# Re-laying the PSUM banks of the fused scatter pass: source rows, degree counts and the adjacency-count accumulator

A Trainium2 kernel in raw Bass, reviewed for correctness before it was run.

## The reference

~~~python
import numpy as np
import jax
import jax.numpy as jnp
def _softmax(x, axis=-1):
    return jax.nn.softmax(x, axis=axis)
def _gelu(x):
    return jax.nn.gelu(x, approximate=True)
def _silu(x):
    return jax.nn.silu(x)
def _sigmoid(x):
    return jax.nn.sigmoid(x)
def _layernorm(x, axis=-1, eps=1e-05):
    m = jnp.mean(x, axis=axis, keepdims=True)
    v = jnp.var(x, axis=axis, keepdims=True)
    return (x - m) / jnp.sqrt(v + eps)
def _scatter_add(tgt, idx, src, axis=0):
    return tgt.at[idx].add(src)
def _segment_sum(src, seg, n):
    return jax.ops.segment_sum(src, seg, n)
kernel_name = 'mk_gnn_resnorm_d4_gnn_r16_f752ca'
def setup_inputs(seed: int=0):
    np.random.seed(seed)
    _w = jnp.asarray
    def _rec_inputs():
        import jax
        import jax.numpy as jnp
        _gk = jax.random.key(seed)
        x = -0.0002117 + 1 * jax.random.normal(jax.random.fold_in(_gk, 1), (6250, 256), jnp.float32)
        src = jax.random.randint(jax.random.fold_in(_gk, 2), (100000,), 0, 6250, jnp.int32)
        dst = jnp.minimum((6250 * jax.random.uniform(jax.random.fold_in(_gk, 3), (100000,)) ** 2.0).astype(jnp.int32), 99999)
        _o = jnp.argsort(dst, stable=True)
        src = src[_o]
        dst = dst[_o]
        edge_weight = jax.random.uniform(jax.random.fold_in(_gk, 13), (100000,), jnp.float32, 0.0, 1)
        return (x, src, dst, edge_weight)
    x, src, dst, edge_weight = _rec_inputs()
    def _L0_gnn_setup():
        import jax, jax.numpy as jnp
        import numpy as np
        N_NODES = 6250
        N_EDGES = 200000
        D_IN = 256
        D_OUT = 256
        key = jax.random.key(seed)
        k1, k2, k3, k4, k5 = jax.random.split(key, 5)
        x = jax.random.normal(k1, (N_NODES, D_IN), dtype=jnp.float32)
        edge_row = jax.random.randint(k2, (N_EDGES,), 0, N_NODES, dtype=jnp.int32)
        edge_col = jax.random.randint(k3, (N_EDGES,), 0, N_NODES, dtype=jnp.int32)
        edge_val = jax.random.uniform(k4, (N_EDGES,), dtype=jnp.float32)
        bound = 1.0 / np.sqrt(D_IN)
        W = jax.random.uniform(k5, (D_OUT, D_IN), dtype=jnp.float32, minval=-bound, maxval=bound)
        return {'x': x, 'edge_row': edge_row, 'edge_col': edge_col, 'edge_val': edge_val, 'W': W}
    _L0_gnn_all = _L0_gnn_setup()
    _L0_gnn_in = {k: v for k, v in _L0_gnn_all.items() if k in ('W',)}
    del _L0_gnn_all
    def _L1_gnn_setup():
        import jax, jax.numpy as jnp
        import numpy as np
        N_NODES = 6250
        BN_EPS = 1e-05
        def gcn_conv(x, src, dst, W, b, n):
            h = x @ W
            loop = jnp.arange(n, dtype=src.dtype)
            s = jnp.concatenate([src, loop])
            d = jnp.concatenate([dst, loop])
            deg = jax.ops.segment_sum(jnp.ones(s.shape, h.dtype), d, num_segments=n)
            dinv = jnp.where(deg > 0, jax.lax.rsqrt(jnp.maximum(deg, 1.0)), 0.0)
            norm = dinv[s] * dinv[d]
            msg = h[s] * norm[:, None]
            out = jax.ops.segment_sum(msg, d, num_segments=n)
            return out + b
        def batch_norm(x, gamma, beta):
            mean = jnp.mean(x, axis=0)
            var = jnp.mean(jnp.square(x - mean), axis=0)
            return (x - mean) * jax.lax.rsqrt(var + BN_EPS) * gamma + beta
        key = jax.random.key(seed)
        ks = jax.random.split(key, 10)
        d0, d1, d2 = (256, 128, 64)
        d_cat = d0 + d1 + d2
        inp = {'node_features': jax.random.normal(ks[0], (N_NODES, d0), jnp.float32), 'edge_idx': jax.random.randint(ks[1], (2, 100000), 0, N_NODES, jnp.int64), 'W1': jax.random.normal(ks[2], (d0, d1), jnp.float32) * (1.0 / np.sqrt(d0)), 'b1': jnp.zeros((d1,), jnp.float32), 'g1': jnp.ones((d1,), jnp.float32), 'be1': jnp.zeros((d1,), jnp.float32), 'W2': jax.random.normal(ks[3], (d1, d2), jnp.float32) * (1.0 / np.sqrt(d1)), 'b2': jnp.zeros((d2,), jnp.float32), 'g2': jnp.ones((d2,), jnp.float32), 'be2': jnp.zeros((d2,), jnp.float32), 'Wfc': jax.random.normal(ks[4], (d_cat, d0), jnp.float32) * (1.0 / np.sqrt(d_cat)), 'bfc': jnp.zeros((d0,), jnp.float32)}
        return inp
    _L1_gnn_all = _L1_gnn_setup()
    _L1_gnn_in = {k: v for k, v in _L1_gnn_all.items() if k in ('W1', 'b1', 'g1', 'be1', 'W2', 'b2', 'g2', 'be2', 'Wfc', 'bfc')}
    del _L1_gnn_all
    def _L2_gnn_setup():
        import jax, jax.numpy as jnp
        import numpy as np
        N = 6250
        D_IN = 256
        D_OUT = 256
        E = 200000
        key = jax.random.key(seed)
        ks = jax.random.split(key, 9)
        x = jax.random.normal(ks[0], (N, D_IN), dtype=jnp.float32)
        edge_src = jax.random.randint(ks[1], (E,), 0, N, dtype=jnp.int32)
        edge_dst = jax.random.randint(ks[2], (E,), 0, N, dtype=jnp.int32)
        edge_weight = jax.random.uniform(ks[3], (E,), dtype=jnp.float32)
        eps = jnp.zeros((1,), dtype=jnp.float32)
        lim1 = 1.0 / np.sqrt(D_IN)
        w1 = jax.random.uniform(ks[4], (D_IN, D_OUT), minval=-lim1, maxval=lim1, dtype=jnp.float32)
        b1 = jax.random.uniform(ks[5], (D_OUT,), minval=-lim1, maxval=lim1, dtype=jnp.float32)
        lim2 = 1.0 / np.sqrt(D_OUT)
        w2 = jax.random.uniform(ks[6], (D_OUT, D_OUT), minval=-lim2, maxval=lim2, dtype=jnp.float32)
        b2 = jax.random.uniform(ks[7], (D_OUT,), minval=-lim2, maxval=lim2, dtype=jnp.float32)
        return {'x': x, 'edge_src': edge_src, 'edge_dst': edge_dst, 'edge_weight': edge_weight, 'eps': eps, 'w1': w1, 'b1': b1, 'w2': w2, 'b2': b2}
    _L2_gnn_all = _L2_gnn_setup()
    _L2_gnn_in = {k: v for k, v in _L2_gnn_all.items() if k in ('eps', 'w1', 'b1', 'w2', 'b2')}
    del _L2_gnn_all
    def _L3_gnn_setup():
        import jax, jax.numpy as jnp
        import numpy as np
        N_NODES = 3125
        N_EDGES = 312500
        WIDTH = 256
        LN_EPS = 1e-05
        def gcn_conv(x, edge_index, W, b):
            n = x.shape[0]
            loops = jnp.arange(n, dtype=edge_index.dtype)
            src = jnp.concatenate([edge_index[0], loops])
            dst = jnp.concatenate([edge_index[1], loops])
            deg = jax.ops.segment_sum(jnp.ones_like(dst, dtype=x.dtype), dst, num_segments=n)
            dinv = jnp.where(deg > 0, jax.lax.rsqrt(deg), 0.0)
            norm = dinv[src] * dinv[dst]
            h = x @ W.T
            msgs = norm[:, None] * h[src]
            out = jax.ops.segment_sum(msgs, dst, num_segments=n)
            return out + b
        def layer_norm(x, gamma, beta):
            mu = jnp.mean(x, axis=-1, keepdims=True)
            var = jnp.mean(jnp.square(x - mu), axis=-1, keepdims=True)
            return (x - mu) * jax.lax.rsqrt(var + LN_EPS) * gamma + beta
        key = jax.random.key(seed)
        k1, k2, k3, k4 = jax.random.split(key, 4)
        x = jax.random.normal(k1, (N_NODES, WIDTH), dtype=jnp.float32)
        edge_index = jax.random.randint(k2, (2, N_EDGES), 0, N_NODES, dtype=jnp.int64)
        W = jax.random.normal(k3, (WIDTH, WIDTH), dtype=jnp.float32) / np.sqrt(WIDTH)
        b = jax.random.normal(k4, (WIDTH,), dtype=jnp.float32) * 0.01
        gamma = jnp.ones((WIDTH,), dtype=jnp.float32)
        beta = jnp.zeros((WIDTH,), dtype=jnp.float32)
        return {'x': x, 'edge_index': edge_index, 'W': W, 'b': b, 'gamma': gamma, 'beta': beta}
    _L3_gnn_all = _L3_gnn_setup()
    _L3_gnn_in = {k: v for k, v in _L3_gnn_all.items() if k in ('W', 'b', 'gamma', 'beta')}
    del _L3_gnn_all
    return {'x': x, 'src': src, 'dst': dst, 'edge_weight': edge_weight, 'L0_gnn_W': _L0_gnn_in['W'], 'L1_gnn_W1': _L1_gnn_in['W1'], 'L1_gnn_b1': _L1_gnn_in['b1'], 'L1_gnn_g1': _L1_gnn_in['g1'], 'L1_gnn_be1': _L1_gnn_in['be1'], 'L1_gnn_W2': _L1_gnn_in['W2'], 'L1_gnn_b2': _L1_gnn_in['b2'], 'L1_gnn_g2': _L1_gnn_in['g2'], 'L1_gnn_be2': _L1_gnn_in['be2'], 'L1_gnn_Wfc': _L1_gnn_in['Wfc'], 'L1_gnn_bfc': _L1_gnn_in['bfc'], 'L2_gnn_eps': _L2_gnn_in['eps'], 'L2_gnn_w1': _L2_gnn_in['w1'], 'L2_gnn_b1': _L2_gnn_in['b1'], 'L2_gnn_w2': _L2_gnn_in['w2'], 'L2_gnn_b2': _L2_gnn_in['b2'], 'L3_gnn_W': _L3_gnn_in['W'], 'L3_gnn_b': _L3_gnn_in['b'], 'L3_gnn_gamma': _L3_gnn_in['gamma'], 'L3_gnn_beta': _L3_gnn_in['beta']}
def reference(x, src, dst, edge_weight, L0_gnn_W, L1_gnn_W1, L1_gnn_b1, L1_gnn_g1, L1_gnn_be1, L1_gnn_W2, L1_gnn_b2, L1_gnn_g2, L1_gnn_be2, L1_gnn_Wfc, L1_gnn_bfc, L2_gnn_eps, L2_gnn_w1, L2_gnn_b1, L2_gnn_w2, L2_gnn_b2, L3_gnn_W, L3_gnn_b, L3_gnn_gamma, L3_gnn_beta):
    import jax
    import jax.numpy as jnp
    def _L0_gnn_ref(x, edge_row, edge_col, edge_val, W):
        import jax, jax.numpy as jnp
        import numpy as np
        N_NODES = 6250
        N_EDGES = 200000
        D_IN = 256
        D_OUT = 256
        msgs = edge_val[:, None] * x[edge_col]
        agg = jax.ops.segment_sum(msgs, edge_row, num_segments=N_NODES)
        return agg @ W.T
    def _L1_gnn_ref(node_features, edge_idx, W1, b1, g1, be1, W2, b2, g2, be2, Wfc, bfc):
        import jax, jax.numpy as jnp
        import numpy as np
        N_NODES = 6250
        BN_EPS = 1e-05
        def gcn_conv(x, src, dst, W, b, n):
            h = x @ W
            loop = jnp.arange(n, dtype=src.dtype)
            s = jnp.concatenate([src, loop])
            d = jnp.concatenate([dst, loop])
            deg = jax.ops.segment_sum(jnp.ones(s.shape, h.dtype), d, num_segments=n)
            dinv = jnp.where(deg > 0, jax.lax.rsqrt(jnp.maximum(deg, 1.0)), 0.0)
            norm = dinv[s] * dinv[d]
            msg = h[s] * norm[:, None]
            out = jax.ops.segment_sum(msg, d, num_segments=n)
            return out + b
        def batch_norm(x, gamma, beta):
            mean = jnp.mean(x, axis=0)
            var = jnp.mean(jnp.square(x - mean), axis=0)
            return (x - mean) * jax.lax.rsqrt(var + BN_EPS) * gamma + beta
        n = node_features.shape[0]
        src, dst = (edge_idx[0], edge_idx[1])
        feats = [node_features]
        x = node_features
        x = gcn_conv(x, src, dst, W1, b1, n)
        x = jax.nn.relu(batch_norm(x, g1, be1))
        feats.append(x)
        x = gcn_conv(x, src, dst, W2, b2, n)
        x = jax.nn.relu(batch_norm(x, g2, be2))
        feats.append(x)
        cat = jnp.concatenate(feats, axis=1)
        return jax.nn.relu(cat @ Wfc + bfc)
    def _L2_gnn_ref(x, edge_src, edge_dst, edge_weight, eps, w1, b1, w2, b2):
        import jax, jax.numpy as jnp
        import numpy as np
        N = 6250
        D_IN = 256
        D_OUT = 256
        E = 200000
        msgs = edge_weight[:, None] * x[edge_src]
        agg = jax.ops.segment_sum(msgs, edge_dst, num_segments=N)
        h = (1.0 + eps[0]) * x + agg
        h = jax.nn.relu(h @ w1 + b1)
        return h @ w2 + b2
    def _L3_gnn_ref(x, edge_index, W, b, gamma, beta):
        import jax, jax.numpy as jnp
        import numpy as np
        N_NODES = 3125
        N_EDGES = 312500
        WIDTH = 256
        LN_EPS = 1e-05
        def gcn_conv(x, edge_index, W, b):
            n = x.shape[0]
            loops = jnp.arange(n, dtype=edge_index.dtype)
            src = jnp.concatenate([edge_index[0], loops])
            dst = jnp.concatenate([edge_index[1], loops])
            deg = jax.ops.segment_sum(jnp.ones_like(dst, dtype=x.dtype), dst, num_segments=n)
            dinv = jnp.where(deg > 0, jax.lax.rsqrt(deg), 0.0)
            norm = dinv[src] * dinv[dst]
            h = x @ W.T
            msgs = norm[:, None] * h[src]
            out = jax.ops.segment_sum(msgs, dst, num_segments=n)
            return out + b
        def layer_norm(x, gamma, beta):
            mu = jnp.mean(x, axis=-1, keepdims=True)
            var = jnp.mean(jnp.square(x - mu), axis=-1, keepdims=True)
            return (x - mu) * jax.lax.rsqrt(var + LN_EPS) * gamma + beta
        h = gcn_conv(x, edge_index, W, b)
        h = layer_norm(h, gamma, beta)
        h = jax.nn.relu(h)
        return h
    edge_index = jnp.stack([src, dst])
    x = _layernorm(x + _L0_gnn_ref(x, src, dst, edge_weight, L0_gnn_W), axis=-1)
    x = _layernorm(x + _L1_gnn_ref(x, edge_index, L1_gnn_W1, L1_gnn_b1, L1_gnn_g1, L1_gnn_be1, L1_gnn_W2, L1_gnn_b2, L1_gnn_g2, L1_gnn_be2, L1_gnn_Wfc, L1_gnn_bfc), axis=-1)
    x = _layernorm(x + _L2_gnn_ref(x, src, dst, edge_weight, L2_gnn_eps, L2_gnn_w1, L2_gnn_b1, L2_gnn_w2, L2_gnn_b2), axis=-1)
    x = _layernorm(x + _L3_gnn_ref(x, edge_index, L3_gnn_W, L3_gnn_b, L3_gnn_gamma, L3_gnn_beta), axis=-1)
    return x
_drawn_inputs = setup_inputs
def setup_inputs(seed=0):
    import zlib
    import numpy as np
    out = dict(_drawn_inputs(seed))
    spreads = {'L1_gnn_b1': (0.0, 0.8),
     'L1_gnn_g1': (1.0, 0.2),
     'L1_gnn_be1': (0.0, 0.1),
     'L1_gnn_b2': (0.0, 0.8),
     'L1_gnn_g2': (1.0, 0.2),
     'L1_gnn_be2': (0.0, 0.329),
     'L1_gnn_bfc': (0.0, 0.1),
     'L3_gnn_gamma': (1.0, 0.2),
     'L3_gnn_beta': (0.0, 0.1)}
    factors = {'L2_gnn_b1': 3.635, 'L3_gnn_b': 4.552}
    for name, (base, spread) in spreads.items():
        noise = np.random.default_rng([zlib.crc32(name.encode()), seed]).standard_normal(out[name].shape)
        drawn = base * np.exp(spread * noise) if base else spread * noise
        out[name] = jnp.asarray(drawn.astype(out[name].dtype))
    for name, factor in factors.items():
        out[name] = (out[name] * factor).astype(out[name].dtype)
    return out
~~~

## The kernel before

This version failed with a data race:

~~~text
PsumBankConflict: PSUM bank conflict (core 0): DVE READ(PSA) and the earlier PE WRITE(PSA) both use PSUM bank 6, partitions 0-31, and nothing orders them: the earlier instruction is PE instruction #60 and engine DVE is only synchronized with PE instructions through #56. Two engines may not access one 2048-byte PSUM bank within the same 32-partition quadrant at the same time, reads included and whether or not their bytes overlap (here partitions 0-127 on PE and 0-127 on DVE): the bank is one single-ported RAM per partition and the hardware does not arbitrate. On trn2 the NEFF runs to completion and NRT reports TRAINIUM_NC_ERROR_TYPE_PSUM_COLLISION (NRT_EXEC_COMPLETED_WITH_ERR, code 1004), a colliding read can return corrupted data and a colliding Activation or DVE write is mostly dropped; measured for every pairing of a PE write, an Activation read or write and a DVE read or write in one block, clean across quadrants and across banks. Order the two with a semaphore wait, or put them on different banks. (neuron-cc's scheduler fences such pairs, in a pass concourse does not run; Tile serializes the accesses to each PSUM bank.)
Prior Instruction I-2078 :  PE Matmult out=[dt.float32@PSA_set+3072:[[4096, 128], [1, 128]]] in=[dt.bfloat16@big_set+9984:[[37888, 128], [1, 128]], dt.bfloat16@onesb_set:[[128, 128], [1, 128]]] start_tensor_calc=False stop_tensor_calc=True tile_size=(128, 128) tile_position=(0, 0) 
[cut]
~~~

Parts that the change does not touch are left out, as marked.

~~~python
import math
import concourse.bass as bass
from concourse import mybir
F32 = mybir.dt.float32
BF16 = mybir.dt.bfloat16
F16 = mybir.dt.float16
I32 = mybir.dt.int32
ALU = mybir.AluOpType
ACT = mybir.ActivationFunctionType
AX = mybir.AxisListType
ET = mybir.EngineType
N = 6250
E = 100000
D = 256
NT = 49
NC = 782
CG = 4
NG = 196
W = 128
AW = 6400
LAST = 6272
RING = 4
EARLY = 6
SRING = 3
AR = N + 128
EPS = 1e-5
ZR0 = 14
ZR = ZR0 + RING * CG
LOADREGS = 14
SPAN = 116
US = 16
UC = NT * US
NWIN = 28
WRING = 4
OHRING = 8
LEAD = 6
def window_bounds():
    b, last = [0], 0.0
    for w in range(1, NWIN + 1):
        c = E / 128 * math.sqrt((last + SPAN) / N)
        step = 4 if w % 4 == 0 else 2 if c < 282 else 1
        b.append(int(c // step) * step)
        last = N * (b[-1] * 128 / E) ** 2
    return b
BND = window_bounds()
TWO = BND[8]
HOT = BND[NWIN]
UNITS = [(c, 2) for c in range(0, TWO, 2)] + [(c, 1) for c in range(TWO, HOT)]
NU = len(UNITS)
WINDOW = [next(w for w in range(NWIN) if c < BND[w + 1]) for c, _ in UNITS]
# ... lines 51 to 58 left out
STEP = unit_steps()
# ... lines 60 to 71 left out
class Count:
    def __init__(self, nc, name):
        self.sem = nc.alloc_semaphore(name)
# ... lines 75 to 88 left out
def build(nc, a, out):
    v, sc, pe, pool, sp = nc.vector, nc.scalar, nc.tensor, nc.gpsimd, nc.sync
    def sb(name, shape, dt=F32):
        return nc.alloc_sbuf_tensor(name, shape, dt)
# ... lines 93 to 99 left out
    Z = rows_buf[:, 0:ZR0, :]
    G = rows_buf[:, ZR0:ZR, :].rearrange("p (r c) d -> p r c d", c=CG)
    S = sb("S", [128, SRING, CG, W])
    rb = rows_buf[:, :, :].rearrange("p r d -> p (r d)")
    S16 = S[:, :, :, :].rearrange("p r j w -> p (r j w)").bitcast(BF16)
    OH = S16[:, 0:SRING * CG * W].rearrange("p (r j w) -> p r j w", r=SRING, j=CG)
    TB = S16[:, 0:4 * 3 * D].rearrange("p (r n) -> p r n", r=4)
    idx = sb("idx", [128, NG * CG], I32)
    early = big[:, 0:2 * LAST]
    key = early[:, 5568:5568 + HOT]
    srcm = early[:, 6352:6352 + HOT]
    iotak = early[:, 7136:7136 + UC // 2].bitcast(F16)
    ohk = early[:, 7528:7528 + OHRING * UC // 2].bitcast(BF16).rearrange("p (r n) -> p r n", r=OHRING)
    ohs = early[:, 10664:10664 + OHRING * 64].bitcast(BF16).rearrange("p (r n) -> p r n", r=OHRING)
    offs = early[0:1, 11176:11176 + NU].bitcast(I32)
    Aw = [accT[:, :, :].rearrange("p h n -> p (h n)")[:, 3136 * i:3136 * i + 3136].bitcast(BF16) for i in range(WRING)]
    cov = sb("cov", [128, HOT], BF16)
    bwi = sb("bwi", [1, NWIN], I32)
    iota16 = sb("iota16", [128, W], BF16)
    full = sb("full", [128, 4 * NWIN])
    okf = sb("okf", [128, 2])
    neg255 = sb("neg255", [128, 1])
    sidx = sb("sidx", [128, CG], I32)
    scur = sb("scur", [128, CG])
    ctl = sb("ctl", [1, 4], I32)
    part = [early[:, 784 * i:784 * i + 784] for i in range(6)]
    tgt = part[0].bitcast(I32)
    srcf, spare, cnt = (q.rearrange("p (g c) -> p g c", c=CG) for q in part[1:4])
    srcA = part[5].rearrange("p (g c) -> p g c", c=CG)
    srch = part[4].bitcast(BF16)[:, 0:784]
    Su = early[:, 4800:5312].bitcast(BF16).rearrange("p (r j w) -> p r j w", r=2, j=CG)
    lower = early[:, 5376:5504]
    identb = early[:, 5504:5568].bitcast(BF16)
    srcl = part[4].bitcast(BF16)[:, 784:1568]
    pidx = sb("pidx", [128, 1])
    wgt = sb("wgt", [128, NG * CG])
    dst0 = sb("dst0", [128, NG, CG])
    cur = sb("cur", [128, NG, CG])
    base0 = sb("base0", [1, NG], I32)
    base = sb("base", [1, NG], I32)
    rnd = sb("rnd", [1, 2], I32)
    XRS = sb("XRS", [128, 8, D])
    XR, XS = XRS[:, 0:4, :], XRS[:, 4:8, :]
    stat = [sb(f"stat{i}", [128, ZR, 6]) for i in range(2)]
    mv = [sb(f"mv{i}", [128, ZR, 2]) for i in range(2)]
    rstd = [sb(f"rstd{i}", [128, ZR]) for i in range(2)]
    nmr = [sb(f"nmr{i}", [128, ZR]) for i in range(2)]
    bst = sb("bst", [128, 25, 6])
    bmv = sb("bmv", [128, 2])
    bsc = sb("bsc", [128, 4])
    dnm = sb("dnm", [128, NT])
    iota = sb("iota", [128, W])
    ident = sb("ident", [128, 128])
    ones = sb("ones", [1, 128])
    onesb = sb("onesb", [128, 128], BF16)
    epsc = sb("epsc", [128, 1])
    e1 = sb("e1", [128, 1])
    W0 = sb("W0", [128, 2, D])
    W1 = sb("W1", [128, 2, 128])
    W2 = sb("W2", [128, 64])
    Wf = sb("Wf", [128, 3, D])
    Wf3 = sb("Wf3", [64, D])
    M1 = sb("M1", [128, 2, D])
    M2 = sb("M2", [128, 2, D])
    W3 = sb("W3", [128, 2, D])
    vec1 = sb("vec1", [128, 3])
    vec2 = sb("vec2", [64, 3])
    mb1 = sb("mb1", [128, 2])
    rowb = sb("rowb", [128, 2, D])
    l3 = sb("l3", [128, 3, D])
    PSA = nc.alloc_psum_tensor("PSA", [128, 4096], F32)
    PS = [PSA[:, 512 * i:512 * i + 512] for i in range(8)]
    AB = PSA[:, 4096 - UC:4096]
    X1 = nc.dram_tensor("X1", [N, D], F32, kind="Internal").ap()
    X2 = nc.dram_tensor("X2", [N, D], F32, kind="Internal").ap()
    X3 = nc.dram_tensor("X3", [N, D], F32, kind="Internal").ap()
    T1 = nc.dram_tensor("T1", [N, 3 * 128], BF16, kind="Internal").ap()
    T2 = nc.dram_tensor("T2", [N, 3 * 64], BF16, kind="Internal").ap()
    T3 = nc.dram_tensor("T3", [N, 3 * D], BF16, kind="Internal").ap()
    Ad = nc.dram_tensor("Ad", [NWIN, 128, LAST], BF16, kind="Internal").ap()
    A = nc.dram_tensor("A", [CG * AR, D], F32, kind="Internal").ap()
    s_edge, s_w = count("s_edge"), count("s_w")
    dsti = S[:, 0:2, :, :].bitcast(I32).rearrange("p a b c -> p (a b c)")[:, 0:NG * CG]
    s_edge.on(sp.dma_start(dsti, a["dst"]), 16)
    s_edge.on(sp.dma_start(idx[:, :], a["src"]), 16)
    s_edge.on(sp.dma_start(wgt[:, :], a["edge_weight"]), 16)
    s_zero = [count(f"s_zero{k}") for k in range(CG)]
    halves = lambda ap: ap.rearrange("(k p) n -> p k n", p=128)
    for dst, src in [
        (W0[:, :, :], halves(a["L0_gnn_W"])), (W1[:, :, :], halves(a["L1_gnn_W1"])), (W2[:, :], a["L1_gnn_W2"]),
        (Wf[:, :, :], halves(a["L1_gnn_Wfc"][0:384, :])), (Wf3[:, :], a["L1_gnn_Wfc"][384:448, :]),
        (M1[:, :, :], halves(a["L2_gnn_w1"])), (M2[:, :, :], halves(a["L2_gnn_w2"])), (W3[:, :, :], halves(a["L3_gnn_W"])),
        (vec1[:, :], a["vec1"]), (vec2[:, :], a["vec2"]), (mb1[:, :], a["L2_gnn_b1"]),
        (rowb[:, 0, :], a["L1_gnn_bfc"]), (rowb[:, 1, :], a["L2_gnn_b2"]), (e1[:, :], a["L2_gnn_eps"]),
        (l3[:, 0, :], a["L3_gnn_b"]), (l3[:, 1, :], a["L3_gnn_gamma"]), (l3[:, 2, :], a["L3_gnn_beta"]),
    ]:
        s_w.on(sp.dma_start(dst, src), 16)
    s_cst, s_d = count("s_cst"), count("s_d")
    def link(ins):
        s_d.on(ins)
        s_d.by(v)
    iti = S[:, 2, 0, :].bitcast(I32)
    s_io = count("s_io")
    s_io.on(pool.iota(iti, pattern=[[1, W]], base=0, channel_multiplier=0))
    pi32 = S[:, 2, 1, 0:1].bitcast(I32)
    s_io.on(pool.iota(pi32, pattern=[[0, 1]], base=0, channel_multiplier=1))
    iki = XRS[:, :, :].rearrange("p r d -> p (r d)")[:, 0:UC].bitcast(I32)
    s_io.on(pool.iota(iki, pattern=[[1, UC]], base=0, channel_multiplier=0))
    s_io.on(pool.memset(accT[:, :, :], 0.0))
    s_io.on(pool.memset(lower[:, :], 1.0))
    s_io.on(pool.memset(ident[:, :], 0.0))
    s_io.by(pool)
    s_cst.on(pool.affine_select(out=ident[:, :], in_=ident[:, :], compare_op=ALU.not_equal, fill=1.0, base=0,
                                pattern=[[-1, 128]], channel_multiplier=1))
    s_cst.on(pool.affine_select(out=lower[:, :], in_=lower[:, :], compare_op=ALU.is_gt, fill=0.0, base=0,
                                pattern=[[-1, 128]], channel_multiplier=1))
    s_cst.by(pool)
    pool.tensor_copy(identb[:, :], ident[:, :])
    pool.memset(ones[:, :], 1.0)
    pool.memset(onesb[:, :], 1.0)
    pool.memset(epsc[:, :], EPS)
    s_cst.on(pool.memset(degB[:, :], 1.0))
    zeros = accT[:, :, :].rearrange("p h n -> p (h n)")
    s_io.by(sp)
    for k in range(CG):
        s_zero[k].on(sp.dma_start(A[AR * k:AR * k + 6272, :].rearrange("(p r) d -> p (r d)", p=128), zeros[:, 0:49 * D]), 16)
        s_zero[k].on(sp.dma_start(A[AR * k + 6272:AR * k + AR, :], zeros[0:AR - 6272, 0:D]), 16)
    s_mn, s_par, s_rnd = count("s_mn"), count("s_par"), count("s_rnd")
    red = Z.rearrange("p a b -> p (a b)")
    mnB, mxB, mxN = (red[:, 256 * i:256 * i + NG] for i in range(3))
    neg = red[:, 1024:1024 + NG * CG]
    dstf, cm = rb[:, 3584:4368], rb[:, 4368:5152]
    wb, off, tmp = (rb[:, o:o + HOT] for o in (5152, 5936, 6720))
    cmg = cm.rearrange("p (g c) -> p g c", c=CG)
    s_edge.by(v)
    link(v.tensor_copy(dst0[:, :, :], dsti.rearrange("p (g c) -> p g c", c=CG)))
    link(v.tensor_copy(dstf, dsti))
    link(v.tensor_scalar(neg, dstf, 0.0, -1.0e6, ALU.is_lt, ALU.mult))
    link(v.tensor_tensor(neg, neg, dstf, ALU.subtract))
    s_mn.on(v.tensor_reduce(mxN, dst0[:, :, :], AX.X, ALU.max))
    s_mn.by(pool)
    RMAX = bass.bass_isa.ReduceOp.max
    s_par.on(pool.partition_all_reduce(cm, neg, 128, RMAX))
# ... lines 243 to 273 left out
    for w in range(NWIN):
        lo, hi = BND[w], BND[w + 1]
        v.tensor_copy(bwi[0:1, w:w + 1], cm[0:1, lo:lo + 1])
        link(v.tensor_copy(wb[:, lo:hi], cm[:, lo:lo + 1].broadcast_to([128, hi - lo])))
    pairs = lambda ap: ap[:, 0:TWO].rearrange("p (u k) -> p u k", k=2)
    link(v.tensor_tensor(pairs(off), pairs(cm)[:, :, 0:1].broadcast_to([128, TWO // 2, 2]), pairs(wb), ALU.subtract))
# ... lines 280 to 300 left out
    LOOP = [ET.Pool, ET.PE, ET.DVE]
# ... lines 302 to 307 left out
    R = nc.values_load(rnd[0:1, 0:1], engines=LOOP0, min_val=1, max_val=1 << 20,
                       skip_runtime_bounds_check_because="worked out from the edges")
    s_g = [nc.alloc_semaphore(f"s_g{i}") for i in range(RING)]
    s_S = nc.alloc_semaphore("s_S")
    s_pe = nc.alloc_semaphore("s_pe")
    s_acc = nc.alloc_semaphore("s_acc")
    s_endp = nc.alloc_semaphore("s_endp")
    s_ende = nc.alloc_semaphore("s_ende")
    s_gop = nc.alloc_semaphore("s_gop")
    s_goe = nc.alloc_semaphore("s_goe")
    s_agg = count("s_agg")
    def aggregate(table, width, acc, weighted):
        H = max(1, width // 128)
        F = min(128, width)
        link(v.tensor_copy(cur[:, :, :], dst0[:, :, :]))
        link(v.tensor_copy(base[:, :], base0[:, :]))
        with nc.Fori(0, R, engines=LOOP):
            for g in range(NG):
# ... lines 326 to 337 left out
                for h in range(H):
                    for j in range(k):
                        last = pe.matmul(PS[g % 2][0:F, W * h:W * h + W], G[:, g % RING, j, F * h:F * h + F],
                                         S[:, g % SRING, j, :], start=j == 0, stop=j == k - 1)
                last.then_inc(s_pe, 1)
            def onehot(g):
                if g >= SRING:
                    v.wait_ge(s_pe, g - SRING + 1)
                for j in range(chunks(g)):
                    c = CG * g + j
                    if weighted:
                        last = v.tensor_scalar(S[:, g % SRING, j, :], iota[:, :], cur[:, g, j:j + 1], wgt[:, c:c + 1],
                                               ALU.is_equal, ALU.mult)
                    else:
                        last = v.tensor_scalar(S[:, g % SRING, j, :], iota[:, :], cur[:, g, j:j + 1], None, ALU.is_equal)
                last.then_inc(s_S, 1)
            onehot(0)
            for g in range(NG):
# ... lines 356 to 530 left out
    def batch_norm(x, F, vec):
        B = 500
# ... lines 533 to 566 left out
    def hybrid(table, width, acc, nw, loops, Tv, loads, Gv, Ab):
        H, F = max(1, width // 128), min(128, width)
# ... lines 569 to 597 left out
        def products():
            def piece(k):
# ... lines 600 to 606 left out
                for h in range(H):
                    for o in range(nb):
                        for part in range(3):
                            r = rows(b + o)
                            at = Ab[k % 3][0:r, 0:512 * nb].rearrange("p (j b w) -> p j b w", j=4, w=W)[:, :, o, :]
                            last = pe.matmul(PS[2 + 2 * (q % 2) + h][0:F, :].rearrange("p (j w) -> p j w", j=4),
                                             Tv(part, h, b + o)[0:r, :], at, start=b + o + part == 0, stop=b + o == NT - 1 and part == 2)
                s_hdn.on(last)
            done = 0
            for i, g in enumerate(cold):
# ... lines 617 to 623 left out
                for h in range(H):
                    for j in range(CG):
                        for part in range(3):
                            o = width * part + F * h
                            last = pe.matmul(PS[i % 2][0:F, W * h:W * h + W], Gv(i % RING, j)[:, o:o + F], OH[:, i % SRING, j, :],
                                             start=j + part == 0, stop=j == CG - 1 and part == 2)
                s_hpe.on(last)
        def sums():
            def onehot(i):
                if i >= SRING:
                    s_hpe.by(v, P0 + i - SRING + 1)
                for j in range(CG):
                    last = v.tensor_scalar(OH[:, i % SRING, j, :], iota16[:, :], dst0[:, cold[i], j:j + 1], None, ALU.is_equal)
                s_hS.on(last)
            def quad(q):
                los = nc.values_load_multi_w_load_instructions(
# ... lines 640 to 642 left out
                for j in range(4):
                    aw = acc(los[j])
                    got = PSA[0:F, 512 * (2 + 2 * (q % 2)):512 * (2 + 2 * (q % 2)) + 512 * H]
                    got = got.rearrange("p (h w) -> p h w", h=H)[:, :, W * j:W * j + W] if H > 1 else got[:, W * j:W * j + W]
                    s_hacc.by(v)
# ... lines 648 to 688 left out
        with nc.Fori(0, m, engines=LOOP):
# ... lines 690 to 695 left out
            for j in range(CG):
                last = v.tensor_scalar(OH[:, 0, j, :], iota16[:, :], scur[:, j:j + 1], None, ALU.is_equal)
            last.then_inc(s_S, 1)
            lo = nc.values_load_multi_w_load_instructions(
                ctl[0:1, 3:4], engines=[ET.DVE], min_val=0, max_val=LAST, skip_runtime_bounds_check_because="held under LAST")[1][0]
            pool.wait_ge(s_S, 1)
            for j in range(CG):
                pool.indirect_dma_start(Gv(0, j), None, table, bass.IndirectOffsetOnAxis(sidx[:, j:j + 1], 0)).then_inc(s_g[0], 16)
            pe.wait_ge(s_S, 2)
            pe.wait_ge(s_g[0], 16 * CG)
            for h in range(H):
                for j in range(CG):
                    for part in range(3):
                        o = width * part + F * h
                        last = pe.matmul(PS[0][0:F, W * h:W * h + W], Gv(0, j)[:, o:o + F], OH[:, 0, j, :],
                                         start=j + part == 0, stop=j == CG - 1 and part == 2)
            last.then_inc(s_pe, 1)
            v.wait_ge(s_pe, 1)
            aw = acc(lo)
            got = PS[0][0:F, 0:W * H]
            if H > 1:
                got = got.rearrange("p (h w) -> p h w", h=H)
            v.tensor_tensor(aw, got, aw, ALU.add).then_inc(s_acc, 1)
            cw, bw = cur[:, bass.ds(at, 1), :], base[0:1, bass.ds(at, 1)]
            v.tensor_scalar(cw, cw, float(W), None, ALU.subtract).then_inc(s_acc, 1)
            v.tensor_scalar(bw, bw, float(W), float(LAST), ALU.add, ALU.min).then_inc(s_acc, 1)
            v.wait_ge(s_acc, 3)
            v.tensor_scalar(ctl[0:1, 3:4], ctl[0:1, 2:3], float(NG - 1), None, ALU.is_lt).then_inc(s_acc, 1)
            v.wait_ge(s_acc, 4)
            v.scalar_tensor_tensor(ctl[0:1, 2:3], ctl[0:1, 2:3], 1.0, ctl[0:1, 3:4], ALU.add, ALU.mult).then_inc(s_acc, 1)
            v.wait_ge(s_acc, 5)
            pool.wait_ge(s_g[0], 16 * CG)
            pool.sem_inc(s_endp, 1)
            pe.sem_inc(s_ende, 1)
            v.wait_ge(s_endp, 1)
            v.wait_ge(s_ende, 1)
            for s in [s_S, s_pe, s_acc, s_endp, s_ende]:
                v.sem_clear(s)
            v.sem_inc(s_gop, 1)
            pool.wait_ge(s_gop, 1)
            pool.sem_clear(s_gop)
            pool.dma_reset(range(s_g[0].num, s_g[0].num + 1))
            pool.sem_clear(s_g[0])
            pool.sem_inc(s_goe, 1)
            pe.wait_ge(s_goe, 1)
            pe.sem_clear(s_goe)
        v.sem_inc(s_agg.sem, 1)
        s_agg.n += 1
    def wide_parts(ap, width):
        return ap.bitcast(BF16).rearrange("p (b n) -> p b n", n=3 * width)
    def load_table(table, view, width):
        for i, (lo, hi) in enumerate(((0, 16), (16, 32), (32, 48))):
            s_ld[i].on(sp.dma_start(view[:, lo:hi, :], table[128 * lo:128 * hi, :].rearrange("(b p) n -> p b n", p=128)), 16)
        s_ld[3].on(sp.dma_start(view[0:rows(48), 48, :], table[cols(48), :]), 16)
    wide = lambda lo: accT[:, :, bass.ds(lo, W)]
    x1T = accT[:, 0, 0:N]
    x2T = accT[0:64, 1, 0:N]
    def spread():
        link(v.tensor_copy(cur[:, :, :], dst0[:, :, :]))
        link(v.tensor_copy(base[:, :], base0[:, :]))
        s_d.by(sp)
        last2 = lambda g: (chunks(g) + 1) // 2
        pairs = lambda g: 2 * g
        with nc.Fori(0, R, engines=LOOP0):
            def load_x(g):
                if g % LOADREGS == 0:
                    spread.los = nc.values_load_multi_w_load_instructions(
                        base[0:1, g:g + LOADREGS], engines=[ET.SP], min_val=0, max_val=LAST,
                        skip_runtime_bounds_check_because="held under LAST")[1]
                if g >= 4:
                    sp.wait_ge(s_Y, 2 * (g - 3))
                sp.dma_start(XR[:, g % 4, :], a["xpad"][bass.ds(spread.los[g % LOADREGS], 128), :]).then_inc(s_x[g % 4], 16)
            def source_rows(g):
                if g >= 2:
                    pe.wait_ge(s_b, g - 1)
                for j in range(chunks(g)):
                    c = CG * g + j
                    o = PS[g % 2][:, 128 * j:128 * j + 128]
                    pe.matmul(o, srch[:, c:c + 1].broadcast_to([128, 128]), identb[:, :], start=True, stop=False)
                    last = pe.matmul(o, srcl[:, c:c + 1].broadcast_to([128, 128]), identb[:, :], start=False, stop=True)
                last.then_inc(s_sr, 1)
            def prepare(g):
                k = chunks(g)
                if g >= 2:
                    v.wait_ge(s_M, g - 1)
                for j in range(k):
                    c = CG * g + j
                    v.tensor_scalar(Su[:, g % 2, j, :], iota[:, :], cur[:, g, j:j + 1], None, ALU.is_equal)
                    v.tensor_scalar(S[:, g % 2, j, :], iota[:, :], cur[:, g, j:j + 1], wgt[:, c:c + 1],
                                    ALU.is_equal, ALU.mult)
                v.wait_ge(s_sr, g + 1)
                v.tensor_tensor(Eq[:, g % 2, 0:k, :], PS[g % 2][:, 0:128 * k].rearrange("p (j e) -> p j e", j=k),
                                srcf[:, g, 0:k].unsqueeze(2).broadcast_to([128, k, 128]), ALU.is_equal).then_inc(s_eq, 1)
                v.wait_ge(s_eq, g + 1)
                for j in range(k):
                    last = v.tensor_tensor_reduce(out=junk[:, j, :], in0=Eq[:, g % 2, j, :], in1=lower[:, :], scale=1.0, scalar=0.0,
                                                  op0=ALU.mult, op1=ALU.add, accum_out=cnt[:, g, j:j + 1])
                last.then_inc(s_cn, 1)
                v.wait_ge(s_cn, 2 * g + 1)
                v.scalar_tensor_tensor(cnt[:, g, 0:k], cnt[:, g, 0:k], 0.0, spare[:, g, 0:k], ALU.is_gt, ALU.mult).then_inc(s_cn, 1)
                v.wait_ge(s_cn, 2 * g + 2)
                v.tensor_tensor(tgt[:, CG * g:CG * g + k], cnt[:, g, 0:k], srcA[:, g, 0:k], ALU.add).then_inc(s_b, 1)
            def routes(g):
                k = chunks(g)
                pe.wait_ge(s_b, g + 1)
                if g >= 1:
                    pe.wait_ge(s_da, g)
                for j in range(k):
                    pe.matmul(PS[6][:, 0:W], onesb[:, :], Su[:, g % 2, j, :], start=j == 0, stop=j == k - 1)
                if g >= 2:
                    pe.wait_ge(s_mc, g - 1)
                for j in range(k):
                    last = pe.matmul(PS[2 + g % 2][:, 128 * j:128 * j + 128], S[:, g % 2, j, :], Eq[:, g % 2, j, :],
                                     start=True, stop=True)
                last.then_inc(s_M, 1)
            def routes_out(g):
                k = chunks(g)
                sc.wait_ge(s_M, g + 1)
                if g >= 2:
                    sc.wait_ge(s_Y, 2 * (g - 1))
                sc.activation(Ms[:, g % 2, 0:128 * k], PS[2 + g % 2][:, 0:128 * k], ACT.Identity).then_inc(s_mc, 1)
            def messages(g):
                pe.wait_ge(s_mc, g + 1)
                pe.wait_ge(s_x[g % 4], 16 * (g // 4 + 1))
                for q in range(2):
                    n = 2 * g + q
                    if n >= 2:
                        pe.wait_ge(s_yc, n - 1)
                    js = [j for j in (2 * q, 2 * q + 1) if j < chunks(g)]
                    for j in js:
                        last = pe.matmul(PS[4 + n % 2][:, D * (j % 2):D * (j % 2) + D], Ms[:, g % 2, 128 * j:128 * j + 128],
                                         XR[:, g % 4, :], start=True, stop=True)
                    if js:
                        last.then_inc(s_Y, 1)
            def onehots(g):
                for u in units_of(g):
                    for c in range(UNITS[u][0], sum(UNITS[u])):
                        if c >= OHRING:
                            v.wait_ge(s_am, next(q for q in range(NU) if sum(UNITS[q]) > c - OHRING) + 1)
                        v.tensor_scalar(ohs[:, c % OHRING, :], iota16[:, :], srcm[:, c:c + 1], None, ALU.is_equal)
                        v.tensor_scalar(ohk[:, c % OHRING, :], iotak, key[:, c:c + 1], None, ALU.is_equal).then_inc(s_ah, 1)
            def build_unit(u):
                if u:
                    pe.wait_ge(s_ae, u)
                lo, hi = UNITS[u][0], sum(UNITS[u])
                for c in range(lo, hi):
                    pe.wait_ge(s_ah, c + 1)
                    pe.matmul(AB[:, 0:UC - 512], ohs[:, c % OHRING, :], ohk[:, c % OHRING, 0:UC - 512], start=c == lo, stop=c == hi - 1)
                    last = pe.matmul(AB[:, UC - 512:UC], ohs[:, c % OHRING, :], ohk[:, c % OHRING, UC - 512:UC],
                                     start=c == lo, stop=c == hi - 1)
                last.then_inc(s_am, 1)
            def unit_out(u):
                w = WINDOW[u]
                if u % LOADREGS == 0:
                    spread.offs = nc.values_load_multi_w_load_instructions(
                        offs[:, u:min(u + LOADREGS, NU)], engines=[ET.DVE], min_val=0, max_val=W - US,
                        skip_runtime_bounds_check_because="held under W - US")[1]
                if u == 0:
                    for k in range(CG):
                        s_zero[k].by(v)
                else:
                    v.wait_ge(s_ae, u)
                if w >= WRING and u == first_unit(w):
                    v.wait_ge(s_az, w - WRING + 1)
                v.wait_ge(s_am, u + 1)
                aw = Aw[w % WRING].rearrange("p (b s) -> p b s", s=W)[:, :, bass.ds(spread.offs[u % LOADREGS], US)]
                v.tensor_tensor(aw, AB.rearrange("p (b s) -> p b s", s=US), aw, ALU.add).then_inc(s_ae, 1)
            def window_out(w):
                sp.wait_ge(s_ae, last_unit(w) + 1)
                if w >= 2:
                    sp.wait_ge(s_aw[w % 2], 16 * (w // 2))
                sp.dma_start(Ad[w, :, :], Aw[w % WRING]).then_inc(s_aw[w % 2], 16)
            def window_clear(w, i):
                sc.wait_ge(s_aw[w % 2], 16 * (w // 2 + 1))
                part = Aw[w % WRING][:, 1568 * i:1568 * i + 1568]
                done = sc.activation(part, part, ACT.Relu, bias=neg255[:, 0:1], accum_out=full[:, 4 * w + i:4 * w + i + 1])
                if i == 3:
                    done.then_inc(s_az, 1)
            ended = [STEP[last_unit(w)] for w in range(NWIN)]
            for w in range(NWIN - WRING):
                assert STEP[first_unit(w + WRING)] >= ended[w] + 10
            def messages_out(g):
                if g >= RING:
                    for j in range(CG):
                        if taken(j, g - RING):
                            sc.wait_ge(s_k[j], 16 * taken(j, g - RING))
                for q in range(2):
                    n = 2 * g + q
                    js = [j for j in (2 * q, 2 * q + 1) if j < chunks(g)]
                    if js:
                        sc.wait_ge(s_Y, n + 1)
                        sc.activation(G[:, g % RING, js[0]:js[-1] + 1, :],
                                      PS[4 + n % 2][:, 0:D * len(js)].rearrange("p (j d) -> p j d", j=len(js)),
                                      ACT.Identity).then_inc(s_yc, 1)
            for g in range(NG):
                load_x(g)
                for w in range(NWIN):
                    if ended[w] + 4 == g:
                        window_out(w)
            source_rows(0)
            for g in range(NG + 1):
                us = units_of(g)
                if g + 1 < NG:
                    source_rows(g + 1)
                for u in us[0:1]:
                    build_unit(u)
                if g < NG:
                    routes(g)
                    routes_out(g)
                if g >= 1:
                    messages(g - 1)
                    messages_out(g - 1)
                for u in us[1:]:
                    build_unit(u)
                for w in range(NWIN):
                    if ended[w] + 6 <= g < ended[w] + 10:
                        window_clear(w, g - ended[w] - 6)
            for w in range(NWIN):
                for i in range(max(0, NG + 1 - ended[w] - 6), 4):
                    window_clear(w, i)
            uses = [0] * CG
            for g in range(NG):
                pool.wait_ge(s_b, g + 1)
                for j in range(chunks(g)):
                    c = CG * g + j
                    if j % 2 == 0:
                        pool.wait_ge(s_yc, 2 * g + j // 2 + 1)
                    n = copy_of(c)
                    if uses[n]:
                        pool.wait_ge(s_k[n], 16 * uses[n])
                    else:
                        s_zero[n].by(pool)
                    uses[n] += 1
                    pool.indirect_dma_start(A, bass.IndirectOffsetOnAxis(tgt[:, c:c + 1], 0), G[:, g % RING, j, :], None,
                                            compute_op=ALU.add).then_inc(s_k[n], 16)
            prepare(0)
            for g in range(NG):
                if g % LOADREGS == 0:
                    los = nc.values_load_multi_w_load_instructions(
                        base[0:1, g:g + LOADREGS], engines=[ET.DVE], min_val=0, max_val=LAST,
                        skip_runtime_bounds_check_because="held under LAST")[1]
                us = units_of(g)
                if g + 1 < NG:
                    prepare(g + 1)
                for u in us[0:1]:
                    unit_out(u)
                v.wait_ge(s_M, g + 1)
                if g:
                    v.wait_ge(s_da, g)
                dw = degB[:, bass.ds(los[g % LOADREGS], W)]
                v.tensor_tensor(dw, PS[6][:, 0:W], dw, ALU.add).then_inc(s_da, 1)
                onehots(g + 1)
                for u in us[1:]:
                    unit_out(u)
            for j in range(CG):
                pool.wait_ge(s_k[j], 16 * taken(j, NG - 1))
            for i in range(2):
                sp.wait_ge(s_aw[i], 16 * (NWIN // 2))
            for e, s in ((pool, s_end[0]), (pe, s_end[1]), (sc, s_end[2]), (sp, s_end[3])):
                e.sem_inc(s, 1)
                v.wait_ge(s, 1)
            v.wait_ge(s_da, NG)
            for s in s_x + s_end + s_aw + [s_sr, s_b, s_eq, s_cn, s_M, s_mc, s_Y, s_yc, s_da, s_ah, s_am, s_ae, s_az]:
                v.sem_clear(s)
            v.tensor_scalar(cur[:, :, :], cur[:, :, :], float(W), None, ALU.subtract).then_inc(s_da, 1)
            v.tensor_scalar(base[:, :], base[:, :], float(W), float(LAST), ALU.add, ALU.min).then_inc(s_da, 1)
            v.wait_ge(s_da, 2)
            v.sem_clear(s_da)
            for i, e in ((0, pool), (1, pe), (3, sp)):
                v.sem_inc(s_go[i], 1)
                e.wait_ge(s_go[i], 1)
                e.sem_clear(s_go[i])
            pool.dma_reset(range(s_k[0].num, s_k[0].num + CG))
            for s in s_k:
                pool.sem_clear(s)
            pool.sem_inc(s_go[2], 1)
            sc.wait_ge(s_go[2], 1)
            sc.sem_clear(s_go[2])
        v.sem_inc(s_agg.sem, 1)
        s_agg.n += 1
        pool.sem_inc(s_spread.sem, 1)
        s_spread.n += 1
    s_x = [nc.alloc_semaphore(f"s_x{i}") for i in range(4)]
    s_k = [nc.alloc_semaphore(f"s_k{i}") for i in range(CG)]
    s_end = [nc.alloc_semaphore(f"s_end{i}") for i in range(4)]
    s_go = [nc.alloc_semaphore(f"s_go{i}") for i in range(4)]
    s_sr, s_b, s_eq, s_cn, s_M, s_mc, s_Y, s_yc, s_da = (
        nc.alloc_semaphore(n) for n in ("s_sr", "s_b", "s_eq", "s_cn", "s_M", "s_mc", "s_Y", "s_yc", "s_da"))
    s_spread = count("s_spread")
    s_ah, s_am, s_ae, s_az = (nc.alloc_semaphore(n) for n in ("s_ah", "s_am", "s_ae", "s_az"))
    s_aw = [nc.alloc_semaphore(f"s_aw{i}") for i in range(2)]
    Eq = Z[:, 0:4, :].rearrange("p a b -> p (a b)").rearrange("p (r j e) -> p r j e", r=2, j=CG)
    Ms = Z[:, 4:8, :].rearrange("p a b -> p (a b)").rearrange("p (r n) -> p r n", r=2)
    junk = Z[:, 8:10, :].rearrange("p a b -> p (a b)").rearrange("p (j e) -> p j e", j=CG)
    spread()
    s_agg.by(sc)
    s_spread.by(sp)
    s_agg.by(pe)
    s_agg.by(v)
    link(v.memset(dnm[:, :], 0.0))
    s_d.by(sc)
    s_dq, s_dr, s_nq = names("dq", "dr", "nq")
    def load_sums(t):
        r, slot = rows(t), t % RING
        if t >= RING:
            s_ta.of(sp, t - RING)
        s_al[slot].mark(t, sp.dma_start(G[0:r, slot, :, :], A.rearrange("(k n) d -> n k d", k=CG)[cols(t), :, :]), 16)
    def add_pairs(t):
        r, slot = rows(t), t % RING
        s_al[slot].of(pool, t)
        s_a1.mark(t, pool.tensor_tensor(G[0:r, slot, 0:2, :], G[0:r, slot, 0:2, :], G[0:r, slot, 2:4, :], ALU.add))
    def add_last(t):
        r, slot = rows(t), t % RING
        s_a1.of(v, t)
        s_a2.mark(t, v.tensor_tensor(G[0:r, slot, 0, :], G[0:r, slot, 0, :], G[0:r, slot, 1, :], ALU.add))
    def turn_sums(t):
        r, slot = rows(t), t % RING
        s_a2.of(pe, t)
        if t >= 2:
            s_ca.of(pe, t - 2)
        for h in range(2):
# ... lines 1017 to 1223 left out
_GIVEN = ["xpad", "src", "dst", "edge_weight", "L0_gnn_W", "L1_gnn_W1", "L1_gnn_W2", "L1_gnn_Wfc", "L1_gnn_bfc", "L2_gnn_eps",
          "L2_gnn_w1", "L2_gnn_b1", "L2_gnn_w2", "L2_gnn_b2", "L3_gnn_W", "L3_gnn_b", "L3_gnn_gamma", "L3_gnn_beta",
          "vec1", "vec2"]
def kernel(**inputs):
# ... lines 1228 to 1249 left out
    for name in _GIVEN:
        x = np.ascontiguousarray(given[name])
        arrays[f"in_{name}"] = x
        args[name] = nc.dram_tensor(f"in_{name}", x.shape, mybir.dt.from_np(x.dtype), kind="ExternalInput").ap()
    out = nc.dram_tensor("out_y", (N, D), F32, kind="ExternalOutput").ap()
# ... lines 1255 to 1258 left out
~~~

## The change

The change gives every PSUM consumer in `spread()` banks of its own, so that the adjacency counts no longer share a bank with the degree counts. `AB` now starts at bank 6 and fills bank 6 and part of bank 7. The degree matmul moves to bank 1. To free that bank, the source rows use bank 0 alone, and PE waits on `s_eq` before it overwrites the previous group's rows.

~~~diff
--- before.py
+++ after.py
@@ -168,9 +168,9 @@
     rowb = sb("rowb", [128, 2, D])
     l3 = sb("l3", [128, 3, D])
     PSA = nc.alloc_psum_tensor("PSA", [128, 4096], F32)
     PS = [PSA[:, 512 * i:512 * i + 512] for i in range(8)]
-    AB = PSA[:, 4096 - UC:4096]
+    AB = PSA[:, 512 * 6:512 * 6 + UC]
     X1 = nc.dram_tensor("X1", [N, D], F32, kind="Internal").ap()
     X2 = nc.dram_tensor("X2", [N, D], F32, kind="Internal").ap()
     X3 = nc.dram_tensor("X3", [N, D], F32, kind="Internal").ap()
     T1 = nc.dram_tensor("T1", [N, 3 * 128], BF16, kind="Internal").ap()
@@ -765,13 +765,13 @@
                 if g >= 4:
                     sp.wait_ge(s_Y, 2 * (g - 3))
                 sp.dma_start(XR[:, g % 4, :], a["xpad"][bass.ds(spread.los[g % LOADREGS], 128), :]).then_inc(s_x[g % 4], 16)
             def source_rows(g):
-                if g >= 2:
-                    pe.wait_ge(s_b, g - 1)
+                if g >= 1:
+                    pe.wait_ge(s_eq, g)
                 for j in range(chunks(g)):
                     c = CG * g + j
-                    o = PS[g % 2][:, 128 * j:128 * j + 128]
+                    o = PS[0][:, 128 * j:128 * j + 128]
                     pe.matmul(o, srch[:, c:c + 1].broadcast_to([128, 128]), identb[:, :], start=True, stop=False)
                     last = pe.matmul(o, srcl[:, c:c + 1].broadcast_to([128, 128]), identb[:, :], start=False, stop=True)
                 last.then_inc(s_sr, 1)
             def prepare(g):
@@ -783,9 +783,9 @@
                     v.tensor_scalar(Su[:, g % 2, j, :], iota[:, :], cur[:, g, j:j + 1], None, ALU.is_equal)
                     v.tensor_scalar(S[:, g % 2, j, :], iota[:, :], cur[:, g, j:j + 1], wgt[:, c:c + 1],
                                     ALU.is_equal, ALU.mult)
                 v.wait_ge(s_sr, g + 1)
-                v.tensor_tensor(Eq[:, g % 2, 0:k, :], PS[g % 2][:, 0:128 * k].rearrange("p (j e) -> p j e", j=k),
+                v.tensor_tensor(Eq[:, g % 2, 0:k, :], PS[0][:, 0:128 * k].rearrange("p (j e) -> p j e", j=k),
                                 srcf[:, g, 0:k].unsqueeze(2).broadcast_to([128, k, 128]), ALU.is_equal).then_inc(s_eq, 1)
                 v.wait_ge(s_eq, g + 1)
                 for j in range(k):
                     last = v.tensor_tensor_reduce(out=junk[:, j, :], in0=Eq[:, g % 2, j, :], in1=lower[:, :], scale=1.0, scalar=0.0,
@@ -800,9 +800,9 @@
                 pe.wait_ge(s_b, g + 1)
                 if g >= 1:
                     pe.wait_ge(s_da, g)
                 for j in range(k):
-                    pe.matmul(PS[6][:, 0:W], onesb[:, :], Su[:, g % 2, j, :], start=j == 0, stop=j == k - 1)
+                    pe.matmul(PS[1][:, 0:W], onesb[:, :], Su[:, g % 2, j, :], start=j == 0, stop=j == k - 1)
                 if g >= 2:
                     pe.wait_ge(s_mc, g - 1)
                 for j in range(k):
                     last = pe.matmul(PS[2 + g % 2][:, 128 * j:128 * j + 128], S[:, g % 2, j, :], Eq[:, g % 2, j, :],
@@ -839,10 +839,10 @@
                     pe.wait_ge(s_ae, u)
                 lo, hi = UNITS[u][0], sum(UNITS[u])
                 for c in range(lo, hi):
                     pe.wait_ge(s_ah, c + 1)
-                    pe.matmul(AB[:, 0:UC - 512], ohs[:, c % OHRING, :], ohk[:, c % OHRING, 0:UC - 512], start=c == lo, stop=c == hi - 1)
-                    last = pe.matmul(AB[:, UC - 512:UC], ohs[:, c % OHRING, :], ohk[:, c % OHRING, UC - 512:UC],
+                    pe.matmul(AB[:, 0:512], ohs[:, c % OHRING, :], ohk[:, c % OHRING, 0:512], start=c == lo, stop=c == hi - 1)
+                    last = pe.matmul(AB[:, 512:UC], ohs[:, c % OHRING, :], ohk[:, c % OHRING, 512:UC],
                                      start=c == lo, stop=c == hi - 1)
                 last.then_inc(s_am, 1)
             def unit_out(u):
                 w = WINDOW[u]
@@ -942,9 +942,9 @@
                 v.wait_ge(s_M, g + 1)
                 if g:
                     v.wait_ge(s_da, g)
                 dw = degB[:, bass.ds(los[g % LOADREGS], W)]
-                v.tensor_tensor(dw, PS[6][:, 0:W], dw, ALU.add).then_inc(s_da, 1)
+                v.tensor_tensor(dw, PS[1][:, 0:W], dw, ALU.add).then_inc(s_da, 1)
                 onehots(g + 1)
                 for u in us[1:]:
                     unit_out(u)
             for j in range(CG):
~~~

## The check

The check is the build for the chip, then a run in the instruction-level simulator with its race detector on. The run must end, and the outputs must be finite and agree with the reference within bounds. The ways it can end:

A. it passes
B. a data race: two accesses to the same memory (SBUF, PSUM or DRAM) that nothing orders, a PSUM bank conflict among them
C. a semaphore race: a wait that different increments can meet, or an increment or clear that is not ordered with a wait and can change what the wait sees
D. deadlock or hang: instructions wait on each other for ever, whether the build finds the cycle, the simulator stops, or the run times out
E. NaN or inf turns up in an output or on the way
F. wrong values: finite, but they differ from the reference by more than the check allows
G. a read of memory that was never written or still holds another tile's data, or an access out of bounds
H. the build refuses the kernel: no space, an operand or instruction that the hardware rules do not allow, or a check of the builder such as low-precision accumulation
I. the chip stops the program with an error

## The review, before the run

**Bank map.** `UC` is 49·16 = 784. `AB = PSA[:, 512 * 6:512 * 6 + UC]` covers columns 3072 to 3855, which is all of bank 6 and 272 columns of bank 7. The two matmuls write `AB[:, 0:512]` and `AB[:, 512:UC]`, so each stays inside one bank. The `ohk` slices move with them, so column k still meets key k. Within `spread()` the map is: bank 0 source rows, bank 1 degrees, 2–3 routes, 4–5 messages, 6–7 counts. No bank has two users.

**Reported conflict.** DVE was synchronized through PE #56, and PE #60 was the last degree matmul in bank 6. With four chunks per group, PE issues 52 matmuls before the first unit at step 2. Four unit matmuls reach #56, and four degree matmuls reach #60. The reader was therefore `unit_out(0)`, and degrees now write bank 1.

**Bank 0, now single-buffered.** PE writes it in `source_rows(g)` after `pe.wait_ge(s_eq, g)`. The only reader is the `Eq` instruction in `prepare`, one increment per group, so count g means group g-1 has been read. In the other direction, `v.wait_ge(s_sr, g + 1)` covers the matmuls. Each column group finishes before the next `start=True`, so clearing the bank's written-bits harms nothing.

**Bank 1.** The writer waits `s_da >= g`. The reader waits `s_M >= g + 1`, which sits on a later PE matmul than the degree group.

**Banks 6–7.** The writer waits `s_ae >= u`, and the reader waits `s_am >= u + 1` on the second half's matmul. Both halves restart at `c == lo`, and no other group opens in these banks during the pass.

**Tighter coupling.** PE step g now needs `prepare(g)`'s `Eq` before `build_unit`. DVE runs `prepare(g)` at the start of its step g-1. It needs `s_sr >= g + 1` from PE step g-1 and `s_M >= g - 1`. The preceding `onehots(g-1)` can wait only on units up to step g-1, never on step g. No cycle is added. At the start, `source_rows(1)` needs only `prepare(0)`, which needs only `source_rows(0)`.

**Dropped `s_b` wait.** It guarded only the two-bank ring. `routes` keeps its own `s_b >= g + 1` before it reads `Su`, `S` and `Eq`.

**One-hot ring.** My estimate is about 410 units and 555 chunks over roughly 190 steps. Three two-chunk units in successive steps would make `onehots(g+1)` wait on the second unit of step g. PE can build that unit after `unit_out(us[0])`. Four such units in a step would hang, but the average is near 2.1. `unit_steps` is not visible.

**Repeated trips.** `s_eq` is cleared by DVE after PE's `s_end[1]`, and PE resumes only on `s_go[1]`. The new PE waiter is covered.

**Other buffers.** `Ms`, `G`, `XR` and the `Aw` ring are guarded by `s_Y`, `s_k`, `s_Y` and `s_az`. None of these changed.

**Numerics.** Key values up to 783 are exact in fp16. Arithmetic and dtypes are unchanged.

**Least trusted place.** The end of the Activation stream deserves the least trust. DVE waits on `s_az` only up to 24 of 28, then clears it after `sc.sem_inc(s_end[2])`. If the last window ends near step 190, its final `window_clear` follows every Activation increment that anyone waits on. The Trainium skill's PSUM page warns that a sequencer-only increment does not signal completion of earlier engine work. Whether the detector applies that to this clear, or to a later reader of `full` or `accT`, cannot be settled from the visible lines. The earlier run stopped at step 2, so the rest of the pass and the `hybrid` layers are not exercised by that result.

The changed lines close on every check. The remaining risk is in code the failed run did not reach.

A 0.53, B 0.14, C 0.10, D 0.06, E 0.01, F 0.10, G 0.03, H 0.02, I 0.01

Forecast: A

## The result

The version failed with a semaphore race.

~~~text
SemaphoreRace: DVE (I-27472) clears semaphore 245:s_az from 28 to 0 but is not ordered after these increments of it, which may then land after it:
  Activation (I-11848) (incremented it to 28)
~~~

## The repair

A later version passed the same check. Against the failing version:

~~~diff
--- before.py
+++ after.py
@@ -949,18 +949,19 @@
                     unit_out(u)
             for j in range(CG):
                 pool.wait_ge(s_k[j], 16 * taken(j, NG - 1))
             for i in range(2):
                 sp.wait_ge(s_aw[i], 16 * (NWIN // 2))
             for e, s in ((pool, s_end[0]), (pe, s_end[1]), (sc, s_end[2]), (sp, s_end[3])):
                 e.sem_inc(s, 1)
                 v.wait_ge(s, 1)
             v.wait_ge(s_da, NG)
+            v.wait_ge(s_az, NWIN)
             for s in s_x + s_end + s_aw + [s_sr, s_b, s_eq, s_cn, s_M, s_mc, s_Y, s_yc, s_da, s_ah, s_am, s_ae, s_az]:
                 v.sem_clear(s)
             v.tensor_scalar(cur[:, :, :], cur[:, :, :], float(W), None, ALU.subtract).then_inc(s_da, 1)
             v.tensor_scalar(base[:, :], base[:, :], float(W), float(LAST), ALU.add, ALU.min).then_inc(s_da, 1)
             v.wait_ge(s_da, 2)
             v.sem_clear(s_da)
             for i, e in ((0, pool), (1, pe), (3, sp)):
                 v.sem_inc(s_go[i], 1)
                 e.wait_ge(s_go[i], 1)
~~~

## Why

**The fault.** The clear of `s_az` at the end of a trip in `spread()` is not ordered after the last increment of it. Activation increments `s_az` once per window, on the fourth clearing activation: `if i == 3:` then `done.then_inc(s_az, 1)`. With `NWIN = 28` the count reaches 28 in a trip.

DVE's only waits on it are in `unit_out`: `v.wait_ge(s_az, w - WRING + 1)` for `w >= WRING`. The largest is w = 27 with `WRING = 4`, which is 24. No instruction waits for 25 to 28.

At the end of the trip DVE relies on the handshake `e.sem_inc(s, 1)` and `v.wait_ge(s, 1)`, with `(sc, s_end[2])` for Activation. That increment is a sequencer operation, attached to no activation. The Trainium skill's PSUM page says such an increment can fire once earlier work is dispatched, before it completes. So `s_end[2]` reaching 1 does not show that the last activation has posted its increment. DVE then runs `v.sem_clear(s)` over a list that ends in `s_az`.

**Why only the increment to 28 is named.** Part i of a window is cleared at trip g = `ended[w] + 6 + i` of the issue loop. What does not fit before the loop ends at g = `NG` = 196 goes to the tail loop, `range(max(0, NG + 1 - ended[w] - 6), 4)`. Activation's increments of `s_mc` and `s_yc` are awaited by PE and Pool, and so reach DVE through other waits. A window clear followed by one of these is ordered with the clear of `s_az` as well.

The last `s_yc` increment is in `messages_out(195)`, which comes before the clears of g = 196. If window 27 ends at step 187 or later, its fourth part has no awaited increment of an activation behind it, just the `sem_inc` of `s_end[2]`. The message naming only 28 fits this, but `unit_steps`, which gives `STEP`, is in lines left out, so it is an inference.

**Other semaphores in the list.** Each has a wait for its last count, direct or through another engine. For example, DVE waits for `s_M` up to `NG`, SP for `s_ae` up to the last unit, PE for `s_mc` up to `NG`, and DVE for `s_da` with `v.wait_ge(s_da, NG)`. `s_az` is the exception.

**The reviewed change.** The new PSUM layout has no part in this. The lines of `s_az` are the same before and after it. The earlier version stopped at a PSUM bank conflict, and that conflict is not what this run reports.

**The repair.** It is one line, `v.wait_ge(s_az, NWIN)`, placed before the clears. It waits on the increment attached to the clearing activation itself, so the clear comes after all 28. The semaphore is cleared every trip, so 28 is the right count on each. The wait closes no cycle, and the later version ran to its end: the last clears need `s_aw` from SP, which needs `s_ae` from DVE's `unit_out` calls, and all of those stand earlier in DVE's order.

This cures the fault and does not merely silence the check. It also puts the last window's clearing before `v.sem_inc(s_agg.sem, 1)`. Whether a data race on `accT` or `full` would have been reported without that line is not settled by the runs.

## On a chip

It could do harm: by the skill's PSUM page a sequencer-only increment can fire before the activation completes, so the clear could land first and leave `s_az` at 1. In a following trip DVE's waits on it would then pass one window early, and counts could be added into a ring slot not yet cleared. This rests on that page and the code; no chip run is shown, and the number of trips `R` is not shown.

## The review in hindsight

The review found the cause and chose another letter. It wrote "DVE waits on `s_az` only up to 24 of 28, then clears it after `sc.sem_inc(s_end[2])`" and cited the rule that such an increment is no completion signal. It then said the matter "cannot be settled from the visible lines", gave C 0.10 and forecast A.

The step that went wrong was leaving this open. No wait on `s_az` reached counts 25 to 28, and the only link left for the final one was the sequencer increment. Its own estimate of "roughly 190 steps" puts window 27's fourth clear at about 199, past `NG` = 196, in the visible tail loop with no awaited increment of an activation behind it. `unit_steps` is left out, so the step was not certain, but C deserved far more than 0.10. The neighbouring `v.wait_ge(s_da, NG)` was a second sign: one semaphore had an explicit full-count wait and `s_az` did not.

"The changed lines close on every check" agrees with the run, which does not report the bank conflict, but the whole pass was under check.

## What to carry to other kernels

For every semaphore cleared at the end of a trip, compare the total of its increments with the largest count anyone waits for, and check that this wait is itself ordered before the clear. Where the waits stop short, as in a ring whose last few slots are never reused, follow the last increments to the clear through increments attached to engine instructions. A standalone `sem_inc` on the producing engine does not count as completion of its earlier work, unless that engine has first waited for that work or drained. When a fix gets past an early failure, check the end-of-loop code that the earlier run never reached.
